# A change to a kernel

A Trainium2 kernel in raw Bass. Each change is traced through the code before it is run; then its result is given, and at the end why.

## The inputs

The reference program's inputs, by name, type and shape:

~~~text
x: float32 [3125, 256]
src: int32 [50000]
dst: int32 [50000]
edge_attr_64: float32 [50000, 64]
edge_weight: float32 [50000]
L0_gnn_W: float32 [512, 256]
L0_gnn_b: float32 [256]
L0_mix_wq: float32 [256, 256]
L0_mix_wk: float32 [256, 256]
L0_mix_wv: float32 [256, 256]
L0_mix_wo: float32 [256, 256]
L0_mix_bo: float32 [256]
L0_mix_ln_k_g: float32 [64]
L0_mix_ln_k_b: float32 [64]
L0_mix_ln_v_g: float32 [64]
L0_mix_ln_v_b: float32 [64]
L0_ffn_router_w: float32 [32, 256]
L0_ffn_router_b: float32 [32]
L0_ffn_W1: float32 [32, 256, 64]
L0_ffn_b1: float32 [32, 64]
L0_ffn_W2: float32 [32, 64, 256]
L0_ffn_b2: float32 [32, 256]
L1_gnn_W1: float32 [256, 256]
L1_gnn_b1: float32 [256]
L1_gnn_W2: float32 [256, 256]
L1_gnn_b2: float32 [256]
L1_gnn_W3: float32 [256, 256]
L1_gnn_b3: float32 [256]
L1_mix_t: float32 [4]
L1_mix_w_qkv: float32 [256, 384]
L1_mix_mem_kv: float32 [2, 4, 32, 4]
L1_mix_w_out: float32 [128, 256]
L1_mix_b_out: float32 [256]
L1_mix_g_out: float32 [256]
L1_mix_g_pre: float32 [256]
L1_ffn_attention_mask: float32 [8, 1, 1, 128]
L1_ffn_wr: float32 [256, 1]
L1_ffn_br: float32 [1]
L1_ffn_w1: float32 [256, 1024]
L1_ffn_b1: float32 [1024]
L1_ffn_w2: float32 [1024, 256]
L1_ffn_b2: float32 [256]
L2_gnn_eps: float32 []
L2_gnn_ee_w1: float32 [64, 256]
L2_gnn_ee_b1: float32 [256]
L2_gnn_ee_w2: float32 [256, 256]
L2_gnn_ee_b2: float32 [256]
L2_gnn_w1: float32 [256, 1024]
L2_gnn_b1: float32 [1024]
L2_gnn_g1: float32 [1024]
L2_gnn_be1: float32 [1024]
L2_gnn_w2: float32 [1024, 1024]
L2_gnn_b2: float32 [1024]
L2_gnn_g2: float32 [1024]
L2_gnn_be2: float32 [1024]
L2_gnn_w3: float32 [1024, 256]
L2_gnn_b3: float32 [256]
L2_gnn_bn_g: float32 [256]
L2_gnn_bn_b: float32 [256]
L2_mix_wq: float32 [256, 256]
L2_mix_bq: float32 [256]
L2_mix_wk: float32 [256, 256]
L2_mix_bk: float32 [256]
L2_mix_wv: float32 [256, 256]
L2_mix_bv: float32 [256]
L2_mix_wo: float32 [256, 256]
L2_mix_bo: float32 [256]
L2_ffn_sW1: float32 [256, 256]
L2_ffn_sb1: float32 [256]
L2_ffn_sW2: float32 [256, 128]
L2_ffn_sb2: float32 [128]
L2_ffn_sW3: float32 [128, 256]
L2_ffn_sb3: float32 [256]
L2_ffn_eW1: float32 [4, 256, 128]
L2_ffn_eb1: float32 [4, 128]
L2_ffn_eW2: float32 [4, 128, 64]
L2_ffn_eb2: float32 [4, 64]
L2_ffn_eW3: float32 [4, 64, 256]
L2_ffn_eb3: float32 [4, 256]
L2_ffn_gW: float32 [256, 4]
L2_ffn_gb: float32 [4]
L3_gnn_W_l: float32 [256, 256]
L3_gnn_b_l: float32 [256]
L3_gnn_W_r: float32 [256, 256]
L3_gnn_gamma: float32 [256]
L3_gnn_beta: float32 [256]
L3_mix_Wq: float32 [256, 256]
L3_mix_Wkv: float32 [512, 256]
L3_mix_Wproj: float32 [256, 256]
L3_mix_bproj: float32 [256]
L3_ffn_gate_w: float32 [256, 16]
L3_ffn_gate_b: float32 [16]
L3_ffn_w1: float32 [16, 256, 512]
L3_ffn_b1: float32 [16, 512]
L3_ffn_w2: float32 [16, 512, 256]
L3_ffn_b2: float32 [16, 256]
L3_ffn_gamma: float32 [256]
L3_ffn_beta: float32 [256]
~~~

## The kernel

This version passes the check below. Parts that the changes do not touch are left out, as marked.

~~~python
from contextlib import ExitStack
import numpy as np
import concourse.bass as bass
from concourse import mybir
F32, BF16, I32, I16 = mybir.dt.float32, mybir.dt.bfloat16, mybir.dt.int32, mybir.dt.int16
ALU = mybir.AluOpType
ACT = mybir.ActivationFunctionType
AX = mybir.AxisListType.X
NODES, D = 3125, 256
T, R = 25, 125
EDGES, CH = 50000, 128
BLK = 8
# ... lines 13 to 21 left out
TABLES = 4
FIVE = 5
EDIM = 64
# ... lines 25 to 44 left out
    def sb(self, name, shape, dt=F32):
        return self.stack.enter_context(self.nc.sbuf_tensor(f"{self.name}_{name}", shape, dt))
    def ps(self, name, shape, dt=F32):
        return self.stack.enter_context(self.nc.psum_tensor(f"{self.name}_{name}", shape, dt))
    def sem(self, name):
        self.sems.append(self.nc.alloc_semaphore(f"{self.name}_{name}"))
        return self.sems[-1]
    def block(self):
        return self.stack.enter_context(self.nc.Block())
def tiles(eng, body):
    with eng.Fori(0, T // 2) as i:
        body(2 * i, 0)
        body(2 * i + 1, 1)
    body(T - 1, 0)
# ... lines 59 to 92 left out
        last = k["A"][:].rearrange("p t n -> p (t n)").bitcast(I32)[:, 0:NB]
# ... lines 94 to 97 left out
        own = s.sb("own", [CH, 1])
# ... lines 99 to 101 left out
        most, before, coef = s.sb("most", [R, 1]), s.sb("before", [R, 2]), s.sb("coef", [R, 2, 7])
# ... lines 103 to 112 left out
        got = [spare[0:R, n * 3 * CH:(n + 1) * 3 * CH].bitcast(I32) for n in range(9)]
# ... lines 114 to 125 left out
        block = s.block()
# ... lines 127 to 230 left out
                dve.tensor_scalar(since[:, n, :], at["steps"], before[:, n:n + 1], None, ALU.is_ge)
                dve.tensor_scalar(tile_since[:, n, :], at["steps"][0:T, :], tile_before[:, n:n + 1], None, ALU.is_ge)
            dve.drain()
            for n in range(2):
                dve.tensor_tensor(since[:, 2 + n, :], since[:, n, :], at["steps"], ALU.mult)
                dve.tensor_tensor(tile_since[:, 2 + n, :], tile_since[:, n, :], at["steps"][0:T, :], ALU.mult)
# ... lines 237 to 294 left out
            pe.matmul(small[0:T, 3:4], at["tile_size"], first[:, 0:1], start=True, stop=True)
# ... lines 296 to 320 left out
def edges_and_counts(nc, d, k):
    LOTS = ((0, 6), (6, 6), (12, 5))
    SETS = ((0, 4, 2), (4, 4, 4), (8, 4, 7), (12, 4, 9), (16, 3, 12), (19, 3, 14), (22, 3, 16))
    NL, NS, RING, ROWS, STORED = len(LOTS), len(SETS), 6, 8, 5
# ... lines 325 to 332 left out
        w1 = s.sb("w1", [EDIM + 1, D])
# ... lines 334 to 339 left out
        earlier = s.sb("earlier", [CH, 6, CH])
# ... lines 341 to 346 left out
        S = [s.sb(f"S{b}", [CH, D])[:] for b in range(3)] + [flat_qkv[:, n * D:(n + 1) * D] for n in range(3)] + [k["fold"][:, n, :] for n in range(2)]
# ... lines 348 to 356 left out
            s.sem, ("loaded", "setup", "row_free", "lot_ready", "to_ready", "set_ready",
                    "P_ready", "P_kept", "hid_ready", "hid_kept", "S_ready", "S_kept", "sum_ready", "sum_kept", "ct_ready",
                    "ct_kept"))
# ... lines 360 to 362 left out
        block = s.block()
# ... lines 364 to 368 left out
            def fetch(at, l, q):
                a, n = LOTS[l][0] + 2 * q, min(2, LOTS[l][1] - 2 * q)
                to = slice(2 * q * CH, (2 * q + n) * CH)
                sp.dma_start(src_row[l][:, to], d["src_row"][:, bass.ds(at + a * CH, n * CH)].broadcast_to((CH, n * CH))
                             ).then_inc(row_in[l], 16)
                sp.dma_start(attr[l][:, to], d["attr"][:, bass.ds(at + a * CH, n * CH)]).then_inc(attr_in[l], 16)
# ... lines 375 to 549 left out
def rest_of_edges(nc, d, k):
    with Stage(nc, "rest") as s:
        iota_r, iota_h = s.sb("iota_r", [CH, R]), s.sb("iota_h", [CH, R], BF16)
        ahead_of, own = s.sb("ahead_of", [CH, CH]), s.sb("own", [CH, 1])
        tile_neg = s.sb("tile_neg", [128, T])
        w1 = s.sb("w1", [EDIM + 1, D])
# ... lines 556 to 561 left out
        to_dst, same, earlier = s.sb("to_dst", [CH, R]), s.sb("same", [CH, CH]), s.sb("earlier", [CH, CH])
        found, moved = s.sb("found", [CH, 1]), s.sb("moved", [CH, 1])
        row, row_q, row_i = s.sb("row", [CH, 1]), s.sb("row_q", [CH, 1]), s.sb("row_i", [CH, 1], I32)
        scatter_to = s.sb("scatter_to", [CH, 1], I32)
        place, onehot = s.sb("place", [CH, 10, R], BF16), s.sb("onehot", [CH, 10, R], BF16)
        P, S, hidden, hid_sum = s.sb("P", [R, CH]), s.sb("S", [CH, D]), s.sb("hidden", [CH, D + 1]), s.sb("hid_sum", [R, D])
# ... lines 568 to 574 left out
            s.sem, ("loaded", "setup", "fetched", "made", "P_ready", "P_kept", "hid_kept", "S_ready", "S_kept", "sum_ready",
                    "added", "to_ready", "hots", "ct_ready", "ct_kept", "landed", "stored", "started", "done"))
        block = s.block()
# ... lines 578 to 595 left out
                sp.dma_start(hid_sum[:].unsqueeze(1), k["hid_dram"][:, bass.ds(tile, 1), :]).then_inc(fetched, 16)
# ... lines 597 to 608 left out
                sp.dma_start(k["hid_dram"][:, bass.ds(tile, 1), :], hid_sum[:].unsqueeze(1)).then_inc(stored, 16)
# ... lines 610 to 631 left out
        def _(dve):
# ... lines 633 to 637 left out
            def body(i):
# ... lines 639 to 694 left out
                dve.drain().then_inc(hots, 1)
# ... lines 696 to 710 left out
        def _(act):
            act.wait_ge(setup, 1)
            def body(i):
                act.wait_ge(P_ready, 2 * i + 2)
                settle(act, started)
                act.activation(P[:], P_ps[:, 0:CH], ACT.Copy).then_inc(P_kept, 1)
# ... lines 717 to 719 left out
                act.activation(S[:], S_ps[:, 0:D], ACT.Copy).then_inc(S_kept, 1)
            every(act, body)
        @block.tensor
        def _(pe):
            pe.wait_ge(loaded, 112)
            pe.wait_ge(setup, 1)
            def body(i):
# ... lines 727 to 731 left out
                pe.matmul(hid_ps[:, 0:D], attr[:], w1[:], start=True, stop=True).then_inc(P_ready, 1)
                pe.wait_ge(P_kept, i + 1)
                settle(pe, started)
                pe.matmul(S_ps[:, 0:D], P[:], k["xn"][:, bass.ds(tile, 1), :].rearrange("p a n -> p (a n)"), start=True,
                          stop=True).then_inc(S_ready, 1)
# ... lines 737 to 739 left out
                pe.wait_ge(hots, i + 1)
                settle(pe, started)
                for l in range(5):
                    to = ct_ps[:, l * R:(l + 1) * R] if l < 4 else ct_ps4[:, 0:R]
                    for x in range(2):
                        counted = pe.matmul(to, place[:, 2 * l + x, :], onehot[:, 2 * l + x, :], start=(x == 0), stop=(x == 1),
# ... lines 746 to 759 stand in the diff
    first_in = outer.sem("first_in")
    with Stage(nc, "early") as s:
        block = s.block()
        @block.sync
        def _(sp):
            for b in range(FIVE):
                sp.dma_start(first[b], k["ct_dram"][b]).then_inc(first_in, 16)
    return first, first_in
def aggregate(nc, d, k, name, x3, first, first_in, source, factor=None, gcn=None):
    times = 3 if gcn else 1
    A, x, wide = k["A"], k["x"], D + 2
    with Stage(nc, name) as s:
# ... lines 772 to 775 left out
        based, one, rest_one, two, parts, over = map(s.sem, ("based", "one", "rest_one", "two", "parts", "over"))
# ... lines 777 to 779 left out
        if gcn:
            tail = k["xnT"][:].rearrange("p c n -> p (c n)")[:, 3 * T * CH // 2:]
            w3, mid = (tail[:, n * 2 * D:(n + 1) * 2 * D].rearrange("p (c n) -> p c n", c=2) for n in range(2))
# ... lines 783 to 785 left out
            b3, u1, u2 = (k["gates"][:, n * D:(n + 1) * D] for n in range(3))
# ... lines 787 to 790 left out
        block = s.block()
# ... lines 792 to 940 left out
    A, x, RING = k["A"], k["x"], 3
    with Stage(nc, name) as s:
        xt = [s.sb(f"xt{b}", [128, 2, R]) for b in range(RING)]
        pt = [s.ps(f"pt{b}", [128, 2, 256]) for b in range(RING)]
        out = [s.ps(f"out{b}", [R, 512]) for b in range(RING)]
        scaled, turned, xt_ready, out_ready, out_free = map(s.sem, ("scaled", "turned", "xt_ready", "out_ready", "out_free"))
        block = s.block()
        @block.scalar
        def _(act):
            for t in range(T):
                act.wait_ge(turned, t + 1)
                if t >= RING:
                    act.wait_ge(out_ready, t - RING + 1)
                act.activation(xt[t % RING][:], pt[t % RING][:, :, 0:R], ACT.Copy).then_inc(xt_ready, 1)
        @block.tensor
        def _(pe):
            def turn(t):
                pe.wait_ge(scaled, t + 1)
                if t >= RING:
                    pe.wait_ge(xt_ready, t - RING + 1)
                for c in range(2):
                    last = pe.transpose(pt[t % RING][:, c, 0:R], A[:, t, c * 128:(c + 1) * 128], k["ident"][0:R, 0:R])
                last.then_inc(turned, 1)
# ... lines 964 to 992 left out
        block = s.block()
# ... lines 994 to 1022 left out
        def _(act):
            act.wait_ge(var_ready, 1)
            act.activation(root[:], rv[:], ACT.Sqrt).then_inc(root_ready, 1)
def norm_turn(nc, d, k, name, source, rows_to, rms=False, x_in=None, xn_free=None):
    LOT = 5
# ... lines 1028 to 1034 left out
        pt = [s.ps(f"pt{b}", [128, 2, 256]) for b in range(4)]
        var_ready, root_ready, scaled, rows_ready, xr_ready, turned, pt_free = map(
            s.sem, ("var_ready", "root_ready", "scaled", "rows_ready", "xr_ready", "turned", "pt_free"))
        block = s.block()
# ... lines 1039 to 1069 left out
            def columns(i):
                for t in range(i * LOT, (i + 1) * LOT):
                    dve.wait_ge(turned, t + 1)
                    dve.tensor_copy(k["xnT"][:, :, t * R:(t + 1) * R], pt[t % 4][:, :, 0:R]).then_inc(pt_free, 1)
# ... lines 1074 to 1110 left out
def ln_sums(nc, d, k, name, wkv, heads):
    hd, G, LOT, RING = D // heads, 2 * heads, 3, 6
    lots = [(a, min(LOT, T - a)) for a in range(0, T, LOT)]
    FEW = 5
# ... lines 1115 to 1123 left out
        row, scaled = s.sb("row", [1, 2 * D]), s.sb("scaled", [128, 2, 128])
# ... lines 1125 to 1127 left out
         ranked) = map(s.sem, ("loaded", "setup", "centred", "kv_ready", "squared", "reduced", "var_ready", "root_ready", "z_ready",
                               "added", "summed", "done", "row_ready", "ranked"))
# ... lines 1130 to 1132 left out
        block = s.block()
# ... lines 1134 to 1265 left out
        bias = s.sb("bias", [R, 2 * D])
# ... lines 1267 to 1276 left out
        loaded, setup, kv_ready, kv_free, z_ready, z_free, part, root_ready, done = map(
            s.sem, ("loaded", "setup", "kv_ready", "kv_free", "z_ready", "z_free",
                    "part", "root_ready", "done"))
        block = s.block()
        @block.sync
        def _(sp):
            sp.dma_start(w[:], wkv).then_inc(loaded, 16)
            sp.dma_start(bias[:], bkv if bkv is not None else d["zero_row"]).then_inc(loaded, 16)
            sp.dma_start(gn[:], gain if gain is not None else d["zero_row"]).then_inc(loaded, 16)
            sp.dma_start(sh[:], shift if shift is not None else d["zero_row"]).then_inc(loaded, 16)
            sp.dma_start(mask[:], d["mask64"] if hd == 64 else d["mask32"]).then_inc(loaded, 16)
            sp.wait_ge(loaded, 80)
# ... lines 1289 to 1384 left out
        loaded, one, two, kept = map(s.sem, ("loaded", "one", "two", "kept"))
        block = s.block()
        dest = m1 if wq is not None else k["fold"]
        @block.sync
        def _(sp):
            sp.dma_start(woT[:], wo).then_inc(loaded, 16)
            sp.dma_start(wqs[:], wq if wq is not None else wo).then_inc(loaded, 16)
            sp.wait_ge(loaded, 32)
# ... lines 1393 to 1414 left out
def two_sources(nc, d, k, name, weight, bias, rows, finish, factors=None, zeroes=False):
# ... lines 1416 to 1418 left out
        xt = [s.sb(f"xt{b}", [128, 2, R]) for b in range(RING)]
        tmp = [s.sb(f"tmp{b}", [R, D]) for b in range(RING)]
        pt = [s.ps(f"pt{b}", [128, 2, 256]) for b in range(RING)]
        out = [s.ps(f"out{b}", [R, 512]) for b in range(RING)]
        loaded, scaled, turned, xt_ready, out_ready, out_free = map(
            s.sem, ("loaded", "scaled", "turned", "xt_ready", "out_ready", "out_free"))
        block = s.block()
# ... lines 1426 to 1459 left out
        def _(act):
            for t in range(T):
                act.wait_ge(turned, t + 1)
                if t >= RING:
                    act.wait_ge(out_ready, t - RING + 1)
                act.activation(xt[t % RING][:], pt[t % RING][:, :, 0:R], ACT.Copy).then_inc(xt_ready, 1)
# ... lines 1466 to 1484 left out
def linear_rows(nc, d, k, name, source, weight, nk, prepare, finish, n_out=D, vectors=(), temps=()):
    with Stage(nc, name) as s:
        w = s.sb("w", [128, nk, n_out])
        vec = [s.sb(f"vec{n}", [R, v[1]]) for n, v in enumerate(vectors)]
        tmp = [s.sb(f"tmp{n}", shape) for n, shape in enumerate(temps)]
        xs = [s.sb(f"xs{b}", [R, nk * 128]) for b in range(2)]
        xt = [s.sb(f"xt{b}", [128, nk, R]) for b in range(2)]
        pt = [s.ps(f"pt{b}", [128, 4, 128]) for b in range(2)]
        out = [s.ps(f"out{b}", [R, 512]) for b in range(2)]
        loaded, xs_ready, turned, xt_ready, out_ready, out_free = map(
            s.sem, ("loaded", "xs_ready", "turned", "xt_ready", "out_ready", "out_free"))
        block = s.block()
# ... lines 1497 to 1499 left out
        def _(sp):
            if in_dram:
                sp.dma_start(w[:], weight).then_inc(loaded, 16)
            for v, t in zip(vectors, vec):
                sp.dma_start(t[:], v[0]).then_inc(loaded, 16)
            sp.wait_ge(loaded, total)
        wt = w if in_dram else weight
        @block.scalar
        def _(act):
            act.wait_ge(loaded, total)
            def body(t, b):
                act.wait_ge(turned, t + 3)
                act.wait_ge(out_ready, t + 1)
                act.activation(xt[b][:], pt[b][:, 0:nk, 0:R], ACT.Copy).then_inc(xt_ready, 1)
            tiles(act, body)
        @block.tensor
        def _(pe):
# ... lines 1517 to 1519 left out
            def turn(t, b):
                pe.wait_ge(xs_ready, t + 1)
                pe.wait_ge(xt_ready, t + 1)
                for c in range(nk):
                    last = pe.transpose(pt[b][:, c, 0:R], xs[b][:, c * 128:(c + 1) * 128], k["ident"][0:R, 0:R])
                last.then_inc(turned, 1)
            def body(t, b):
                pe.wait_ge(xt_ready, t + 3)
                pe.wait_ge(out_free, t + 1)
                for c in range(nk):
                    last = pe.matmul(out[b][:, 0:n_out], xt[b][:, c, :], wt[:, c, :], start=(c == 0), stop=(c == nk - 1))
                last.then_inc(out_ready, 1)
            pe.sem_inc(xt_ready, 2)
            ahead(turn, body, False)(pe)
        @block.vector
        def _(dve):
            dve.wait_ge(loaded, total)
            dve.sem_inc(out_free, 2)
            def before(t, b):
                dve.wait_ge(turned, t + 1)
                prepare(dve, t, xs[b], vec, tmp)
                dve.drain().then_inc(xs_ready, 1)
            def body(t, b):
                dve.wait_ge(out_ready, t + 3)
                finish(dve, t, out[b][:, 0:n_out].rearrange("p (a n) -> p a n", a=1), vec, tmp)
                dve.drain().then_inc(out_free, 1)
            ahead(before, body, True)(dve)
def copy_in(source):
# ... lines 1548 to 1573 stand in the diff
        w = s.sb("w", [128, 2, n_out])
        bc = s.sb("bc", [R, n_out])
        out = [s.ps(f"out{b}", [R, 512]) for b in range(RING)]
        loaded, out_ready, out_free = map(s.sem, ("loaded", "out_ready", "out_free"))
        block = s.block()
        total = 16 * (1 + (bias is not None))
        @block.sync
        def _(sp):
            sp.dma_start(w[:], weight).then_inc(loaded, 16)
            if bias is not None:
                sp.dma_start(bc[:], bias).then_inc(loaded, 16)
            sp.wait_ge(loaded, total)
# ... lines 1586 to 1626 left out
        loaded, to_exp, exped = s.sem("loaded"), s.sem("to_exp"), s.sem("exped")
        block = s.block()
        soft = kind == "soft_two"
        @block.sync
        def _(sp):
            sp.dma_start(down[:].rearrange("p a n -> p (a n)"), d["down"][:, 32 - E:32]).then_inc(loaded, 16)
            sp.wait_ge(loaded, 16)
# ... lines 1634 to 1649 left out
            dve.tensor_copy(k["hots"][0][:, 0:T * E].rearrange("p (t e) -> p t e", e=E), one[:])
# ... lines 1651 to 1655 left out
            dve.tensor_copy(k["hots"][1][:, 0:T * E].rearrange("p (t e) -> p t e", e=E), two[:])
# ... lines 1657 to 1683 left out
def rank_gate(nc, d, k, name, keep):
    SHIFTS = (25, 18, 11, 4, 0)
# ... lines 1686 to 1879 left out
        def _(sp):
            sp.dma_start(above[:], d["above"]).then_inc(loaded, 16)
            sp.dma_start(numbers[:], d["numbers"]).then_inc(loaded, 16)
# ... lines 1883 to 1947 left out
def unsort_rows(nc, d, k, name, into, combine):
    LOT = 5
# ... lines 1950 to 1953 left out
        def _(pool):
            for t in range(T):
                for slot, to in enumerate(into):
                    pool.indirect_dma_start(to[:, t, :], None, k["result_dram"],
                                            bass.IndirectOffsetOnAxis(ap=k["pos"][:, t, slot:slot + 1], axis=0)
                                            ).then_inc(got[t // LOT], 16)
        @block.vector
        def _(dve):
            for i in range(T // LOT):
                dve.wait_ge(got[i], 16 * LOT * len(into))
                for t in range(i * LOT, (i + 1) * LOT):
                    combine(dve, t)
# ... lines 1966 to 2022 left out
            def turn(g):
                pe.wait_ge(x_in, 16 * g + 16)
                for c in range(2):
                    last = pe.transpose(pt[:, c, 0:128], xr[:, c * 128:(c + 1) * 128], k["ident"][:])
                last.then_inc(turned, 1)
# ... lines 2028 to 2125 left out
            def turn(g):
                pe.wait_ge(x_in[g % XB], 16 * (g // XB) + 16)
                if g >= 2:
                    pe.wait_ge(xT_ready, g - 1)
                for c in range(2):
                    last = pe.transpose(pt[g % 2][:, c, :], xr[g % XB][:, c * 128:(c + 1) * 128], k["ident"][:])
                last.then_inc(turned, 1)
# ... lines 2133 to 2204 left out
def softmax_keys(nc, d, k, name):
    C = 128
    with Stage(nc, name) as s:
# ... lines 2208 to 2230 left out
        def _(sp):
            for to, src in ((w, d["w_qkv"]), (g_pre, d["g_pre"]), (w_out, d["w_out"]), (mask, d["mask32"]),
                            (mem_k, d["mem_k"]), (mem_v, d["mem_v"])):
                sp.dma_start(to[:], src).then_inc(loaded, 16)
            sp.wait_ge(loaded, 96)
        @block.gpsimd
        def _(pool):
            def fetch(t, b):
                pool.wait_ge(kv_ready, t + 1)
                pool.tensor_copy(xt[b][:], k["xnT"][:, :, rows(t)]).then_inc(xt_ready, 1)
            tiles(pool, fetch)
# ... lines 2242 to 2262 left out
            def body(t, b):
                dve.wait_ge(kv_ready, t + 3)
                dve.wait_ge(used, t + 1)
                dve.tensor_copy(ks[b][:], kv_ps[b][0:R, 0:C])
                dve.tensor_copy(vs[b][:], kv_ps[b][0:R, C:2 * C])
                dve.drain().then_inc(kept, 1)
# ... lines 2269 to 2276 left out
        def _(act):
            act.wait_ge(low_ready, 1)
            act.activation(mem_e[:], mem_k[:], ACT.Exp, bias=low[:]).then_inc(mem_ready, 1)
            def body(t, b):
                act.wait_ge(kv_ready, t + 1)
                settle(act, started)
                act.activation(ke[b][:], keys[:, rows(t)], ACT.Exp, bias=low[:]).then_inc(ke_ready, 1)
            tiles(act, body)
        @block.tensor
        def _(pe):
# ... lines 2287 to 2297 left out
            pe.transpose(kv_ps[0][0:4, 0:C], mem_e[:], k["ident"][:]).then_inc(mem_turned, 1)
# ... lines 2299 to 2301 left out
            def make(t, b):
                pe.wait_ge(ke_ready, t + 1)
                pe.wait_ge(xt_ready, t + 1)
# ... lines 2305 to 2309 left out
            def add(t, b):
                pe.wait_ge(kept, t + 1)
                pe.matmul(acc[:, 0:C], vs[b][:], ks[b][:], start=False, stop=False, skip_group_check=True)
                pe.matmul(acc_sum[:, 0:1], ks[b][:], ones[:], start=False, stop=False,
                          skip_group_check=True).then_inc(used, 1)
# ... lines 2315 to 2318 left out
def batch(nc, name, sb_shapes, dve_steps, act_steps):
    with Stage(nc, name) as s:
        ts = [s.sb(f"t{n}", shape) for n, shape in enumerate(sb_shapes)]
        to_act, to_dve = s.sem("to_act"), s.sem("to_dve")
        block = s.block()
        @block.vector
        def _(dve):
            dve_steps(dve, ts, to_act, to_dve)
        @block.scalar
        def _(act):
            act_steps(act, ts, to_act, to_dve)
def mlp_ln(nc, d, k):
    H = 1024
    with Stage(nc, "mlp") as s:
        w2 = s.sb("w2", [128, 8, H])
# ... lines 2334 to 2343 stand in the diff
        stats, mv = s.sb("stats", [R, 2, 6]), s.sb("mv", [R, 2])
# ... lines 2345 to 2376 stand in the diff
                pe.wait_ge(zn_ready[layer], t + 1)
                for c in range(8):
                    last = pe.transpose(t_ps[:, c, 0:R], zn[layer][:, c * 128:(c + 1) * 128], k["ident"][0:R, 0:R])
# ... lines 2380 to 2412 stand in the diff
                act.wait_ge(inv_ready[layer], t + 1)
                act.activation(zn[layer][:], z[layer], ACT.Identity, bias=shift[layer][:],
                               scale=inv[layer][:]).then_inc(zn_ready[layer], 1)
            def relu(t, layer):
                g, be = ((g1, be1), (g2, be2))[layer]
                for c in range(8):
                    if c % 4 == 0:
# ... lines 2420 to 2441 stand in the diff
                    dve.wait_ge(h_ready[layer], 2 * t + (o + 1))
                    dve.tensor_tensor(z[layer][:, o * 512:(o + 1) * 512], h_ps[layer][:, o, :],
                                      bias[:, o * 512:(o + 1) * 512], ALU.add)
# ... lines 2445 to 2452 left out
                dve.drain()
                dve.scalar_tensor_tensor(shift[layer][:], mv[:, 0:1], -1.0, inv[layer][:], ALU.mult, ALU.mult)
# ... lines 2455 to 2473 stand in the diff
        ew1, ew2, ew3 = s.sb("ew1", [128, 4, 2, 128]), s.sb("ew2", [128, 4, 64]), s.sb("ew3", [65, 4, D])
        sb1, sb2 = s.sb("sb1", [128, 2]), s.sb("sb2", [128, 1])
# ... lines 2476 to 2479 left out
        sb3 = s.sb("sb3", [R, D])
        a_ps = [s.ps(f"a_ps{b}", [128, 512]) for b in range(2)]
        b_ps = s.ps("b_ps", [128, 512])
        o_ps = s.ps("o_ps", [R, 3, 512])
# ... lines 2484 to 2487 left out
        def _(sp):
            for to, name in ((sw1, "s_w1"), (sw2, "s_w2"), (sw3, "s_w3"), (ew1, "e_w1"), (ew2, "e_w2"), (ew3, "e_w3"),
                             (sb1, "s_b1"), (sb2, "s_b2"), (eb1, "e_b1"), (eb2, "e_b2"), (sb3, "sb3")):
                sp.dma_start(to[:], d[name]).then_inc(loaded, 16)
            sp.wait_ge(loaded, 176)
# ... lines 2493 to 2528 left out
        def _(act):
            act.wait_ge(loaded, 176)
            def group(t, g, n, p):
                for net in range(5):
                    m = 5 * n + net
                    act.wait_ge(one_ready, m + 1)
                    for o in range(2 if net == 0 else 1):
                        act.activation(h1[:, o, 0:g * R], a_ps[o][:, 0:g * R], ACT.Relu,
                                       bias=sb1[:, o:o + 1] if net == 0 else eb1[:, net - 1:net])
                    act.drain().then_inc(one_kept, 1)
                    act.wait_ge(two_ready, m + 1)
                    if net == 0:
                        act.activation(h2[:, 0:g * R], b_ps[:, 0:g * R], ACT.Relu, bias=sb2[:]).then_inc(two_kept, 1)
                    else:
                        act.activation(h2e[0:64, 0:g * R], b_ps[0:64, 0:g * R], ACT.Relu,
                                       bias=eb2[:, net - 1:net]).then_inc(two_kept, 1)
            groups(act, group)
        @block.vector
# ... lines 2547 to 2559 stand in the diff
                    dve.drain().then_inc(out_free, 1)
            groups(dve, group)
def mix_and_aggregate(nc, d, k, name, wkv, bkv, wq, bq, wo, bo, greatest, factor):
    STATIC, SLOT = 4 * FIVE, 14
    A, x, xn, xnT = k["A"], k["x"], k["xn"], k["xnT"]
    with Stage(nc, name) as s:
        flat_B = k["B"][:].rearrange("p t n -> p (t n)").bitcast(BF16)
# ... lines 2567 to 2570 left out
        w, bias, mask = s.sb("w", [128, 2, 2 * D]), s.sb("bias", [R, 2 * D]), s.sb("mask", [128, 128])
# ... lines 2572 to 2576 left out
        norm, inv = s.sb("norm", [R, 8, 1]), s.sb("inv", [R, 8, 1])
        xt = [qkv[:, b * 2 * R:(b + 1) * 2 * R].rearrange("p (c n) -> p c n", c=2) for b in range(2)]
# ... lines 2579 to 2581 left out
        pt, out = acc[2][:].rearrange("p (c n) -> p c n", c=2), acc[3:5]
        (w_in, loaded, setup, kv_ready, kv_kept, low_ready, exp_ready, z_ready, summed, added, based, one, rest_one, two, parts,
         acc_ready, acc_free, sums_done, kvT_ready, folded, fold_kept, q_ready, q_kept, q_low, q_exp, qs_ready, turned, xt_ready,
         out_ready, out_kept) = map(s.sem, (
# ... lines 2586 to 2588 left out
        first_in = [s.sem(f"first_in{g}") for g in range(5)]
# ... lines 2590 to 2597 left out
        def _(sp):
            sp.dma_start(w[:], wkv).then_inc(w_in, 16)
            sp.dma_start(bias[:], bkv if bkv is not None else d["zero_row"]).then_inc(w_in, 16)
            for g in range(5):
                part = slice(g * 5 * CH, (g + 1) * 5 * CH)
                for b in range(FIVE):
                    sp.dma_start(ct[b][:, part], k["ct_dram"][b][:, part]).then_inc(first_in[g], 16)
# ... lines 2605 to 2611 left out
            def fetch(i, b):
                sp.wait_ge(acc_ready, FIVE * i + (STATIC - FIVE + b + 1))
                sp.dma_start(ct[b], k["ct_dram"][bass.ds(FIVE * i + (STATIC + b), 1)].rearrange("a p n -> (a p) n")).then_inc(ct_in[b], 16)
# ... lines 2615 to 2746 left out
        def _(dve):
# ... lines 2748 to 2827 left out
            for n in range((STATIC - FIVE) * T):
                t, src = FIVE + n // T, n % T
                if n % SLOT == 0:
# ... lines 2831 to 2833 left out
                    if 2 <= u <= T + 1:
                        dve.wait_ge(out_ready, u - 1)
                        dve.wait_ge(based, u - 1)
# ... lines 2837 to 2859 left out
def scaled_steps(nc, d, k, name, source, func, steps, vectors=()):
    with Stage(nc, name) as s:
        vec = [s.sb(f"vec{n}", [R, v[1]]) for n, v in enumerate(vectors)]
# ... lines 2863 to 2865 left out
        def _(sp):
            for v, t in zip(vectors, vec):
                sp.dma_start(t[:], v[0]).then_inc(loaded, 16)
            if vectors:
                sp.wait_ge(loaded, 16 * len(vectors))
        @block.scalar
        def _(act):
            with act.Fori(0, T) as t:
                act.activation(source[:, bass.ds(t, 1), :].rearrange("p a n -> p (a n)"),
                               source[:, bass.ds(t, 1), :].rearrange("p a n -> p (a n)"), func,
                               bias=col(k["shift"], t), scale=col(k["scale"], t)).then_inc(scaled, 1)
        @block.vector
        def _(dve):
            if vectors:
                dve.wait_ge(loaded, 16 * len(vectors))
            with dve.Fori(0, T // 5) as i:
                dve.wait_ge(scaled, 5 * i + 5)
                to = lambda array: array[:, bass.ds(5 * i, 5), :]
                steps(dve, to(source), to, vec)
# ... lines 2885 to 2898 stand in the diff
        for n in ("rel_v", "src_v", "weight_v", "row_v", "moved_v"):
            k[n] = s.sb(n, [CH, T * SLOTS])
# ... lines 2901 to 2915 left out
    gates = k["gates"][:, 0:T * 32].rearrange("p (t e) -> p t e", e=32)
# ... lines 2917 to 2924 left out
def layer1(nc, d, k):
    x, xn, A, B = k["x"], k["xn"], k["A"], k["B"]
    def dve_steps(dve, ts, to_act, to_dve):
        dve.tensor_scalar(k["deg1"][:], k["deg"][:], 1.0, None, ALU.add)
        dve.tensor_scalar(ts[0][:], k["deg"][:], 1.0, None, ALU.max)
        dve.drain().then_inc(to_act, 1)
        dve.reciprocal(k["rdeg"][:], ts[0][:])
        dve.wait_ge(to_dve, 1)
        dve.reciprocal(k["dinv"][:], ts[1][:])
    def act_steps(act, ts, to_act, to_dve):
        act.wait_ge(to_act, 1)
        act.activation(ts[1][:], k["deg1"][:], ACT.Sqrt).then_inc(to_dve, 1)
# ... lines 2937 to 2942 left out
    def q_dve(dve, ts, to_act, to_dve):
# ... lines 2944 to 2947 left out
        dve.drain().then_inc(to_act, 1)
        dve.wait_ge(to_dve, 1)
# ... lines 2950 to 2954 left out
    def q_act(act, ts, to_act, to_dve):
        act.wait_ge(to_act, 1)
        act.activation(q, q, ACT.Exp).then_inc(to_dve, 1)
    with Stage(nc, "gcn") as s:
        first, first_in = load_first(nc, d, k, s)
# ... lines 2960 to 2964 left out
        def rms_add(dve, part, to, vec):
# ... lines 2966 to 2968 left out
            dve.tensor_tensor(part, part, to(xn), ALU.add)
            dve.drain()
            dve.tensor_tensor(to(x), to(x), part, ALU.add)
        scaled_steps(nc, d, k, "l1y", B, ACT.Identity, rms_add, vectors=[(d["m1_g"], D)])
        x3, w = s.sb("x3", [R, T, 3, D + 2], BF16), s.sb("w", [128, 2, D])
        aggregate(nc, d, k, "l1a", x3, first, first_in, xn, gcn=w)
        gcn_linear(nc, d, k, "l1w", w)
# ... lines 2976 to 2987 stand in the diff
    with Stage(nc, "eps") as s:
        raw, ready = s.sb("raw", [R, 1]), s.sem("ready")
        block = s.block()
        @block.sync
        def _(sp):
            sp.dma_start(raw[:], d["eps"]).then_inc(ready, 16)
        @block.vector
        def _(dve):
# ... lines 2996 to 3019 stand in the diff
    mix_and_aggregate(nc, d, k, "l3a", d["m3_wkv"], None, d["m3_wq"], None, d["m3_wo"], d["m3_bo"], True, None)
    def to_b(dve, t, row):
        dve.tensor_copy(B[:, t, :], row)
    two_sources(nc, d, k, "l3g", d["g3_w"], d["g3_b"], A, to_b, factors=k["rdeg"])
    row_stats(nc, d, k, "l3p", B, "norm")
    def unit(dve, part, to, vec):
# ... lines 3026 to 3029 left out
    gates = k["gates"][:, 0:T * 16].rearrange("p (t e) -> p t e", e=16)
# ... lines 3031 to 3075 left out
            def _(sp):
                sp.dma_start(out, k["x"][:]).then_inc(stored, 16)
                sp.wait_ge(stored, 16)
def lay_out(i):
    def row(v, n=R):
        return np.repeat(np.asarray(v).reshape(1, -1), n, axis=0)
    def chunks(w):
        w = np.asarray(w)
        return w.reshape(-1, 128, w.shape[1]).transpose(1, 0, 2)
    def columns(v, p=128):
        return np.asarray(v).reshape(-1, p).T
# ... lines 3087 to 3120 left out
    d = {
# ... lines 3122 to 3152 left out
        "f1_b1": columns(i["L1_ffn_b1"]),
        "f1_w2": np.asarray(i["L1_ffn_w2"]).reshape(2, 4, 128, D).transpose(0, 2, 1, 3),
        "f1_b2": row(i["L1_ffn_b2"]),
        "m2_wq": chunks(i["L2_mix_wq"]), "m2_bq": row(i["L2_mix_bq"]),
        "m2_wkv": chunks(join(i["L2_mix_wk"], i["L2_mix_wv"])),
        "m2_bkv": row(join(i["L2_mix_bk"], i["L2_mix_bv"], axis=0)),
# ... lines 3159 to 3165 stand in the diff
        "m_g2": columns(i["L2_gnn_g2"]), "m_be2": columns(i["L2_gnn_be2"]),
        "bn_g": row(i["L2_gnn_bn_g"]), "bn_b": row(i["L2_gnn_bn_b"]),
        "gW": chunks(i["L2_ffn_gW"]), "gb": row(i["L2_ffn_gb"]), "sb3": row(i["L2_ffn_sb3"]),
        "s_w1": chunks(i["L2_ffn_sW1"]), "s_w2": chunks(i["L2_ffn_sW2"]), "s_w3": i["L2_ffn_sW3"],
# ... lines 3170 to 3202 left out
~~~

## The check

Each version is built for the chip and then run in the instruction-level simulator with its race detector on. The run must end, and the outputs must be finite and agree with the reference within bounds. A version can fail by a data race, a semaphore race, a deadlock, NaN or inf, wrong values, a read of memory that it has not written, or a refusal by the build. The simulator fills memory that was never written with NaN and refuses most reads of bytes that still belong to an earlier tile.

## Change 1, to the kernel above

~~~diff
--- before.py
+++ after.py
@@ -746,14 +746,6 @@
                                             skip_group_check=True)
                 counted.then_inc(ct_ready, 1)
             every(pe, body)
-def load_hidden(nc, d, k):
-    with Stage(nc, "hidin") as s:
-        got = s.sem("got")
-        block = s.block()
-        @block.sync
-        def _(sp):
-            sp.dma_start(k["B"][:], k["hid_dram"]).then_inc(got, 16)
-            sp.wait_ge(got, 16)
 def load_first(nc, d, k, outer):
     spare = k["xnT"][0:R].rearrange("p c n -> p (c n)").bitcast(BF16)
     first = [spare[:, b * T * CH:(b + 1) * T * CH] for b in range(3)] + [outer.sb(f"first{b}", [R, T * CH], BF16)[:] for b in range(2)]
@@ -1548,26 +1540,19 @@
     def prepare(dve, t, xs, vec, tmp):
         dve.tensor_copy(xs[:].rearrange("p (a n) -> p a n", a=1), source[:, bass.ds(t, 1), :])
     return prepare
-def elementwise(nc, d, k, name, fn, vectors=(), temps=()):
+def whole_rows(nc, d, k, name, steps, vectors=()):
     with Stage(nc, name) as s:
         vec = [s.sb(f"vec{n}", [R, v[1]]) for n, v in enumerate(vectors)]
-        tmp = [[s.sb(f"tmp{n}{b}", shape) for n, shape in enumerate(temps)] for b in range(2)]
         loaded = s.sem("loaded")
         block = s.block()
         @block.sync
         def _(sp):
             for v, t in zip(vectors, vec):
                 sp.dma_start(t[:], v[0]).then_inc(loaded, 16)
-            if vectors:
-                sp.wait_ge(loaded, 16 * len(vectors))
         @block.vector
         def _(dve):
-            if vectors:
-                dve.wait_ge(loaded, 16 * len(vectors))
-            def body(t, b):
-                fn(dve, t, vec, tmp[b])
-                dve.drain()
-            tiles(dve, body)
+            dve.wait_ge(loaded, 16 * len(vectors))
+            steps(dve, vec)
 def project(nc, d, k, name, weight, n_out, into, bias=None, add=False):
     RING = 4
     with Stage(nc, name) as s:
@@ -2334,10 +2319,13 @@
         spare = k["xnT"][:].rearrange("p c n -> p (c n)")
         w1 = spare[:, 0:2 * H].rearrange("p (c n) -> p c n", c=2)
         w3 = spare[:, 2 * H:2 * H + 8 * D].rearrange("p (c n) -> p c n", c=8)
-        b1, b2, b3 = s.sb("b1", [R, H]), s.sb("b2", [R, H]), s.sb("b3", [R, 1, D])
+        b1, b2, b3, often = s.sb("b1", [R, H]), s.sb("b2", [R, H]), k["hots"][0][:, 0:D], k["hots"][0][:, D:2 * D]
         g1, be1, g2, be2 = (s.sb(n, [128, 8]) for n in ("g1", "be1", "g2", "be2"))
-        xs = k["hots"][0][:, 0:D]
-        xt = s.sb("xt", [128, 2, R])
+        ee_w, ee_b, own = s.sb("ee_w", [128, 2, D]), s.sb("ee_b", [128, 2]), s.sb("own", [128, 2])
+        hid = [k["gates"][:, n * D:(n + 1) * D] for n in range(3)]
+        columns_of = k["w_qkv"][:].rearrange("p c n -> p (c n)")
+        hidT = [columns_of[:, n * 2 * R:(n + 1) * 2 * R].rearrange("p (c n) -> p c n", c=2) for n in range(2)]
+        xt = [s.sb(f"xt{n}", [128, 2, R]) for n in range(2)]
         z = [spare[0:R, 2 * H + 8 * D + n * H:2 * H + 8 * D + (n + 1) * H] for n in range(2)]
         zn = [s.sb(f"zn{n}", [R, H]) for n in range(2)]
         hT = [s.sb(f"hT{n}", [128, 8, R]) for n in range(2)]
@@ -2345,32 +2333,62 @@
         v1, root, inv, shift = ([s.sb(f"{a}{n}", [R, 1]) for n in range(2)] for a in ("v1", "root", "inv", "shift"))
         h_ps = [s.ps(f"h_ps{n}", [R, 2, 512]) for n in range(2)]
         t_ps = s.ps("t_ps", [128, 8, 128])
-        pt = s.ps("pt", [128, 2, 256])
+        pt = s.ps("pt", [128, 4, 128])
         y_ps = s.ps("y_ps", [R, 512])
-        loaded, xs_ready, turned, xt_ready, y_ready = map(s.sem, ("loaded", "xs_ready", "turned", "xt_ready", "y_ready"))
+        (first_in, often_in, rest_in, owned, based, hid_turned, hidT_ready, summed, xt_ready, y_ready, y_kept) = map(
+            s.sem, ("first_in", "often_in", "rest_in", "owned", "based", "hid_turned", "hidT_ready", "summed", "xt_ready", "y_ready", "y_kept"))
+        w2_in = [s.sem(f"w2_in{n}") for n in range(4)]
+        hid_in = [s.sem(f"hid_in{n}") for n in range(3)]
         h_ready, var_ready, root_ready, inv_ready, zn_ready, zt_ready, hT_ready = (
             [s.sem(f"{a}{n}") for n in range(2)]
             for a in ("h_ready", "var_ready", "root_ready", "inv_ready", "zn_ready", "zt_ready", "hT_ready"))
         block = s.block()
         @block.sync
         def _(sp):
-            for to, name in ((w1, "m_w1"), (w2, "m_w2"), (w3, "m_w3"), (b1, "m_b1"), (b2, "m_b2"),
-                             (g1, "m_g1"), (be1, "m_be1"), (g2, "m_g2"), (be2, "m_be2")):
-                sp.dma_start(to[:], d[name]).then_inc(loaded, 16)
-            sp.dma_start(b3[:].rearrange("p a n -> p (a n)"), d["m_b3"]).then_inc(loaded, 16)
-            sp.wait_ge(loaded, 160)
+            def fetch(t):
+                if t >= 3:
+                    sp.wait_ge(hid_turned, t - 2)
+                sp.dma_start(hid[t % 3], k["hid_dram"][:, t, :]).then_inc(hid_in[t % 3], 16)
+            sp.dma_start(often, d["ee_b2"]).then_inc(often_in, 16)
+            for t in range(3):
+                fetch(t)
+            for to, name in ((ee_w, "ee_w2"), (ee_b, "ee_b1c")):
+                sp.dma_start(to[:], d[name]).then_inc(first_in, 16)
+            sp.dma_start(w1, d["m_w1"]).then_inc(first_in, 16)
+            for to, name in ((b1, "m_b1"), (g1, "m_g1"), (be1, "m_be1")):
+                sp.dma_start(to[:], d[name]).then_inc(first_in, 16)
+            for n in range(4):
+                sp.dma_start(w2[:, 2 * n:2 * n + 2, :], d["m_w2"][:, 2 * n:2 * n + 2, :]).then_inc(w2_in[n], 16)
+            for to, name in ((b2[:], "m_b2"), (g2[:], "m_g2"), (be2[:], "m_be2"), (b3, "m_b3")):
+                sp.dma_start(to, d[name]).then_inc(rest_in, 16)
+            sp.dma_start(w3, d["m_w3"]).then_inc(rest_in, 16)
+            for t in range(3, T):
+                fetch(t)
         @block.tensor
         def _(pe):
-            pe.wait_ge(loaded, 160)
+            def turn_hidden(t):
+                pe.wait_ge(hid_in[t % 3], 16 * (t // 3) + 16)
+                if t:
+                    pe.wait_ge(hidT_ready, t)
+                    pe.wait_ge(xt_ready, t - 1)
+                for c in range(2):
+                    last = pe.transpose(pt[:, 2 + c, 0:R], hid[t % 3][:, c * 128:(c + 1) * 128], k["ident"][0:R, 0:R])
+                last.then_inc(hid_turned, 1)
+            def sum_columns(t):
+                pe.wait_ge(based, t + 1)
+                pe.wait_ge(hidT_ready, t + 1)
+                for c in range(2):
+                    part = slice(c * 128, (c + 1) * 128)
+                    pe.matmul(pt[:, c, 0:R], k["A"][:, t, part], k["ident"][0:R, 0:R], start=True, stop=False, skip_group_check=True)
+                    for i in range(2):
+                        last = pe.matmul(pt[:, c, 0:R], ee_w[:, i, part], hidT[t % 2][:, i, :], start=False, stop=(i == 1),
+                                         skip_group_check=True)
+                last.then_inc(summed, 1)
             def first_layer(t):
-                pe.wait_ge(xs_ready, t + 1)
-                for c in range(2):
-                    last = pe.transpose(pt[:, c, 0:R], xs[:, c * 128:(c + 1) * 128], k["ident"][0:R, 0:R])
-                last.then_inc(turned, 1)
                 pe.wait_ge(xt_ready, t + 1)
                 for o in range(2):
                     for c in range(2):
-                        last = pe.matmul(h_ps[0][:, o, :], xt[:, c, :], w1[:, c, o * 512:(o + 1) * 512],
+                        last = pe.matmul(h_ps[0][:, o, :], xt[t % 2][:, c, :], w1[:, c, o * 512:(o + 1) * 512],
                                          start=(c == 0), stop=(c == 1))
                     last.then_inc(h_ready[0], 1)
             def turn(t, layer):
@@ -2380,33 +2398,52 @@
                     if c % 4 == 3:
                         last.then_inc(zt_ready[layer], 1)
             def second_layer(t):
-                turn(t, 0)
                 for o in range(2):
                     for c in range(8):
+                        if t == 0 and o == 0 and c % 2 == 0:
+                            pe.wait_ge(w2_in[c // 2], 16)
                         if o == 0:
                             pe.wait_ge(hT_ready[0], 8 * t + (c + 1))
                         last = pe.matmul(h_ps[1][:, o, :], hT[0][:, c, :], w2[:, c, o * 512:(o + 1) * 512],
                                          start=(c == 0), stop=(c == 7))
                     last.then_inc(h_ready[1], 1)
             def last_layer(t):
-                turn(t, 1)
+                if t:
+                    pe.wait_ge(y_kept, t)
                 for c in range(8):
                     pe.wait_ge(hT_ready[1], 8 * t + (c + 1))
                     last = pe.matmul(y_ps[:, 0:D], hT[1][:, c, :], w3[:, c, :], start=(c == 0), stop=(c == 7))
                 last.then_inc(y_ready, 1)
+            turn_hidden(0)
+            pe.wait_ge(first_in, 96)
+            sum_columns(0)
+            turn_hidden(1)
             first_layer(0)
-            with pe.Fori(0, T - 1) as t:
+            pe.wait_ge(rest_in, 80)
+            for t in range(T):
+                turn(t, 0)
+                if t + 1 < T:
+                    sum_columns(t + 1)
                 second_layer(t)
-                first_layer(t + 1)
+                if t + 1 < T:
+                    first_layer(t + 1)
+                turn(t, 1)
+                if t + 2 < T:
+                    turn_hidden(t + 2)
                 last_layer(t)
-            second_layer(T - 1)
-            last_layer(T - 1)
         @block.scalar
         def _(act):
-            act.wait_ge(loaded, 160)
+            act.wait_ge(first_in, 96)
+            def hidden_columns(t):
+                act.wait_ge(hid_turned, t + 1)
+                if t >= 2:
+                    act.wait_ge(summed, t - 1)
+                for c in range(2):
+                    last = act.activation(hidT[t % 2][:, c, :], pt[:, 2 + c, 0:R], ACT.Identity, bias=own[:, c:c + 1])
+                last.then_inc(hidT_ready, 1)
             def columns(t):
-                act.wait_ge(turned, t + 1)
-                act.activation(xt[:], pt[:, :, 0:R], ACT.Copy).then_inc(xt_ready, 1)
+                act.wait_ge(summed, t + 1)
+                act.activation(xt[t % 2][:], pt[:, 0:2, 0:R], ACT.Copy).then_inc(xt_ready, 1)
             def normed(t, layer):
                 act.wait_ge(var_ready[layer], t + 1)
                 act.activation(root[layer][:], v1[layer][:], ACT.Sqrt).then_inc(root_ready[layer], 1)
@@ -2420,22 +2457,27 @@
                         act.wait_ge(zt_ready[layer], 2 * t + (c // 4 + 1))
                     act.activation(hT[layer][:, c, :], t_ps[:, c, 0:R], ACT.Relu, bias=be[:, c:c + 1],
                                    scale=g[:, c:c + 1]).then_inc(hT_ready[layer], 1)
+            act.wait_ge(owned, 1)
+            hidden_columns(0)
             columns(0)
+            hidden_columns(1)
             normed(0, 0)
-            with act.Fori(0, T - 1) as t:
+            act.wait_ge(rest_in, 80)
+            for t in range(T):
                 relu(t, 0)
-                columns(t + 1)
+                if t + 1 < T:
+                    columns(t + 1)
                 normed(t, 1)
                 relu(t, 1)
-                normed(t + 1, 0)
-            relu(T - 1, 0)
-            normed(T - 1, 1)
-            relu(T - 1, 1)
+                if t + 2 < T:
+                    hidden_columns(t + 2)
+                if t + 1 < T:
+                    normed(t + 1, 0)
         @block.vector
         def _(dve):
-            dve.wait_ge(loaded, 160)
-            def fetch(t):
-                dve.tensor_copy(xs.rearrange("p (a n) -> p a n", a=1), k["A"][:, bass.ds(t, 1), :]).then_inc(xs_ready, 1)
+            def base(t):
+                dve.scalar_tensor_tensor(k["A"][:, t, :], often, k["deg1"][:, t:t + 1], k["A"][:, t, :], ALU.mult,
+                                         ALU.add).then_inc(based, 1)
             def norm(t, layer):
                 bias = (b1, b2)[layer]
                 for o in range(2):
@@ -2455,19 +2497,23 @@
                 dve.drain().then_inc(inv_ready[layer], 1)
             def result(t):
                 dve.wait_ge(y_ready, t + 1)
-                row = y_ps[:, 0:D].rearrange("p (a n) -> p a n", a=1)
-                dve.tensor_tensor(k["B"][:, bass.ds(t, 1), :], row, b3[:], ALU.add)
-                dve.drain()
-                dve.tensor_tensor(k["B"][:, bass.ds(t, 1), :], k["B"][:, bass.ds(t, 1), :], k["xn"][:, bass.ds(t, 1), :], ALU.add)
-            fetch(0)
+                dve.tensor_tensor(k["B"][:, t, :], y_ps[:, 0:D], b3, ALU.add).then_inc(y_kept, 1)
+                dve.drain()
+                dve.tensor_tensor(k["B"][:, t, :], k["B"][:, t, :], k["xn"][:, t, :], ALU.add)
+            dve.wait_ge(often_in, 16)
+            for t in range(3):
+                base(t)
+            dve.wait_ge(first_in, 96)
+            dve.tensor_scalar(own[:], ee_b[:], 0.0, None, ALU.max).then_inc(owned, 1)
             norm(0, 0)
-            with dve.Fori(0, T - 1) as t:
-                fetch(t + 1)
+            dve.wait_ge(rest_in, 80)
+            for t in range(T):
                 norm(t, 1)
-                norm(t + 1, 0)
+                if t + 1 < T:
+                    norm(t + 1, 0)
                 result(t)
-            norm(T - 1, 1)
-            result(T - 1)
+                if t + 3 < T:
+                    base(t + 3)
 def small_experts(nc, d, k, into):
     with Stage(nc, "ffn2") as s:
         sw1, sw2, sw3 = s.sb("sw1", [128, 2, 256]), s.sb("sw2", [128, 2, 128]), s.sb("sw3", [128, D])
@@ -2547,13 +2593,15 @@
         def _(dve):
             dve.memset(h2e[64:65, :], 1.0).then_inc(out_free, 1)
             dve.wait_ge(loaded, 176)
+            dve.tensor_tensor(into[:], into[:], sb3[:].unsqueeze(1).broadcast_to((R, T, D)), ALU.add)
+            dve.drain()
             def group(t, g, n, p):
                 for net in range(5):
                     dve.wait_ge(out_ready, 5 * n + net + 1)
                     for j in range(g):
                         to = into[:, bass.ds(t + j, 1), :].rearrange("p a n -> p (a n)")
                         if net == 0:
-                            dve.tensor_tensor(to, o_ps[:, j, 0:D], sb3[:], ALU.add)
+                            dve.tensor_tensor(to, o_ps[:, j, 0:D], to, ALU.add)
                         else:
                             dve.scalar_tensor_tensor(to, o_ps[:, j, 0:D], k["gates"][:, bass.ds((t + j) * 4 + (net - 1), 1)],
                                                      to, ALU.mult, ALU.add)
@@ -2885,14 +2933,6 @@
                 dve.drain()
 def col(array, t):
     return array[:, bass.ds(t, 1), :].rearrange("p a n -> p (a n)")
-def add_to_x(nc, d, k, name, relu):
-    x, A = k["x"], k["A"]
-    def dve_steps(dve, ts, to_act, to_dve):
-        if relu:
-            dve.scalar_tensor_tensor(x[:], A[:], 0.0, x[:], ALU.max, ALU.add)
-        else:
-            dve.tensor_tensor(x[:], x[:], A[:], ALU.add)
-    batch(nc, name, [], dve_steps, lambda act, ts, to_act, to_dve: act.nop())
 def layer0(nc, d, k):
     x, xn, A = k["x"], k["xn"], k["A"]
     with Stage(nc, "edges") as s:
@@ -2976,12 +3016,13 @@
     norm_turn(nc, d, k, "l1u", x, xn)
     project(nc, d, k, "l1v", d["f1_wr"], 1, k["gates"][:, 0:T].rearrange("p (t e) -> p t e", e=1), d["f1_br"])
     rank_gate(nc, d, k, "l1i", NODES // 2 - 1)
-    def gated_bias(dve, t, vec, tmp):
-        dve.scalar_tensor_tensor(A[:, bass.ds(t, 1), :], vec[0][:].unsqueeze(1), k["gates"][:, bass.ds(2 * t, 1)],
-                                 xn[:, bass.ds(t, 1), :], ALU.mult, ALU.add)
-    elementwise(nc, d, k, "l1b", gated_bias, vectors=[(d["f1_b2"], D)])
-    experts(nc, d, k, "l1e", 2, 128, 4, ACT.Gelu_apprx_tanh, d["f1_w1"], d["f1_b1"], d["f1_w2"], A)
-    add_to_x(nc, d, k, "l1z", False)
+    def gated_bias(dve, vec):
+        dve.tensor_tensor(x[:], x[:], xn[:], ALU.add)
+        dve.drain()
+        for t in range(T):
+            dve.scalar_tensor_tensor(x[:, t, :], vec[0][:], k["gates"][:, 2 * t:2 * t + 1], x[:, t, :], ALU.mult, ALU.add)
+    whole_rows(nc, d, k, "l1b", gated_bias, vectors=[(d["f1_b2"], D)])
+    experts(nc, d, k, "l1e", 2, 128, 4, ACT.Gelu_apprx_tanh, d["f1_w1"], d["f1_b1"], d["f1_w2"], x)
 def layer2(nc, d, k):
     x, xn, A, B = k["x"], k["xn"], k["A"], k["B"]
     norm_turn(nc, d, k, "l2n", x, xn)
@@ -2996,24 +3037,13 @@
             dve.wait_ge(ready, 16)
             dve.tensor_scalar(k["eps2"][:], raw[:], 2.0, None, ALU.add)
     mix_and_aggregate(nc, d, k, "l2a", d["m2_wkv"], d["m2_bkv"], d["m2_wq"], d["m2_bq"], d["m2_wo"], d["m2_bo"], False, k["eps2"][:])
-    load_hidden(nc, d, k)
-    def self_hidden(dve, t, xs, vec, tmp):
-        dve.scalar_tensor_tensor(xs[:].unsqueeze(1), vec[0][:].unsqueeze(1), 0.0, B[:, bass.ds(t, 1), :], ALU.max, ALU.add)
-    def add_messages(dve, t, out, vec, tmp):
-        dve.tensor_tensor(tmp[0][:], out, A[:, bass.ds(t, 1), :], ALU.add)
-        dve.drain()
-        dve.scalar_tensor_tensor(A[:, bass.ds(t, 1), :], vec[1][:].unsqueeze(1), k["deg1"][:, bass.ds(t, 1)], tmp[0][:],
-                                 ALU.mult, ALU.add)
-    linear_rows(nc, d, k, "l2h", B, d["ee_w2"], 2, self_hidden, add_messages,
-                vectors=[(d["ee_b1"], D), (d["ee_b2"], D)], temps=[[R, 1, D]])
     mlp_ln(nc, d, k)
     add_affine(nc, d, k, "l2b", B, d["bn_g"], d["bn_b"], True)
     norm_turn(nc, d, k, "l2u", x, xn)
     gates = k["gates"][:, 0:T * 4].rearrange("p (t e) -> p t e", e=4)
     project(nc, d, k, "l2v", d["gW"], 4, gates, d["gb"])
     gate(nc, d, k, "l2i", 4, "soft_two")
-    small_experts(nc, d, k, A)
-    add_to_x(nc, d, k, "l2z", False)
+    small_experts(nc, d, k, x)
 def layer3(nc, d, k):
     x, xn, A, B = k["x"], k["xn"], k["A"], k["B"]
     norm_turn(nc, d, k, "l3n", x, xn)
@@ -3159,7 +3189,7 @@
         "m2_wo": chunks(i["L2_mix_wo"]), "m2_bo": row(i["L2_mix_bo"]),
         "eps": row(i["L2_gnn_eps"]),
         "ee_w1": join(i["L2_gnn_ee_w1"], np.asarray(i["L2_gnn_ee_b1"]).reshape(1, -1), axis=0),
-        "ee_b1": row(i["L2_gnn_ee_b1"]), "ee_w2": chunks(i["L2_gnn_ee_w2"]), "ee_b2": row(i["L2_gnn_ee_b2"]),
+        "ee_b1c": columns(i["L2_gnn_ee_b1"]), "ee_w2": chunks(i["L2_gnn_ee_w2"]), "ee_b2": row(i["L2_gnn_ee_b2"]),
         "m_w1": chunks(i["L2_gnn_w1"]), "m_w2": chunks(i["L2_gnn_w2"]), "m_w3": chunks(i["L2_gnn_w3"]),
         "m_b1": row(i["L2_gnn_b1"]), "m_b2": row(i["L2_gnn_b2"]), "m_b3": row(i["L2_gnn_b3"]),
         "m_g1": columns(i["L2_gnn_g1"]), "m_be1": columns(i["L2_gnn_be1"]),
~~~

### Trace

1. The hunks, in order.
 - `load_hidden` is removed. It filled `k["B"]` from `hid_dram`.
 - `elementwise` becomes `whole_rows`, with one DVE body after a wait on `loaded`.
 - `mlp_ln` buffers: `often` and `b3` go to `hots[0]`, `hid` to `gates`, `hidT` to `w_qkv`. `xt` gets two slots, and `pt` becomes `[128, 4, 128]`.
 - `mlp_ln` semaphores: `loaded` splits into `first_in`, `often_in`, `rest_in`, `w2_in`, `hid_in`. New ones are `owned`, `based`, `hid_turned`, `hidT_ready`, `summed`, `y_kept`.
 - `mlp_ln` streams on SP, PE, ACT and DVE are reordered around hidden rows.
 - `small_experts` adds `sb3` to all of `into` first.
 - `add_to_x` is removed; layers 1 and 2 accumulate into `x`; `l2h` is removed; `ee_b1` becomes `ee_b1c`.

2. DMA counts. `first_in` gets ee_w, ee_b, w1, b1, g1, be1: 6 × 16 = 96, the awaited value. `rest_in` gets b2, g2, be2, b3, w3: 80, also as awaited. Each `w2_in[n]` gets one 16, and `second_layer(0)` waits at c = 0, 2, 4, 6. Every wait is for a full total, so no partial count can satisfy one.

3. The `hid` ring. Can a fetch overwrite a slot being read? `fetch(3)` waits `hid_turned >= 1`, which is transpose 0 of slot 0 finished; `fetch(24)` waits 22, tile 21 of slot 0. PE waits `hid_in[t % 3]` at 16*(t//3)+16: 16 for t=0, 32 for t=3, 144 for t=24. Only one DMA per slot semaphore is in flight. The ring closes. The row shape `hid_dram[:, t, :]` agrees with the `hid_dram[:, bass.ds(tile, 1), :]` store.

4. PSUM space. `h_ps` takes 2 × 2 banks, `t_ps` 2, `y_ps` 1, `pt` 4 × 128 × 4 = 2048 bytes, 1. The total is 8 banks, so it fits, but the hidden transposes (columns 2, 3) and the sums (columns 0, 1) now share one bank.

5. Accumulation in `pt`. For each c, the start matmul is followed by its two accumulating matmuls before the next c starts. A start clears the bank's bits, but the other columns hold finished values whose data stay. The finished sum at c=0 survives the start at c=1. The arithmetic is A^T plus ee_w^T times hidT, with hidT = hidden^T + max(ee_b, 0), matching the old `self_hidden` and `add_messages`; `base` adds `often * deg1`.

6. Bank sharing in the first trips. PE issues `turn_hidden(0)`, `sum_columns(0)`, `turn_hidden(1)`, `first_layer(0)`. ACT issues `hidden_columns(0)`, `columns(0)`, `hidden_columns(1)`. Before `sum_columns(0)`, PE waits `hidT_ready >= 1`, so ACT's read of columns 2, 3 is over. The last sum matmul raises `summed` to 1, and ACT then runs `act.activation(xt[0][:], pt[:, 0:2, 0:R], ACT.Copy)`.
 What holds `turn_hidden(1)` until that read ends? Its waits are `hid_in[1] >= 16`, `hidT_ready >= 1` (already met before `sum_columns(0)`) and `pe.wait_ge(xt_ready, t - 1)`, which is `xt_ready >= 0`. That last one is always true. So nothing orders the transposes into `pt[:, 2:4]` after ACT's read of `pt[:, 0:2]`. They follow directly on PE while `summed` releases ACT.
 The columns are disjoint, but bank and quadrants are the same. The Trainium skill's PSUM page states that a TensorE write and a ScalarE read on one bank and quadrant collide even at disjoint columns, and asks for guards by bank × quadrant.

7. The same pair in the loop. At trip t, `first_layer(t + 1)` waits `xt_ready >= t + 2`, so `columns(t + 1)` is done before `turn_hidden(t + 2)`. At t=0 that is `xt_ready >= 2` before `turn_hidden(2)`; at t=22, 24 before `turn_hidden(24)`. `sum_columns(t + 1)` waits `hidT_ready >= t + 2`, so `hidden_columns(t + 1)` is done as well. Later trips are ordered; only the prologue call is bare.

8. Deadlock. At trip t, PE's `turn(t, 0)` needs `normed(t, 0)`, issued earlier on ACT. `columns(t + 1)` needs `summed >= t + 2`, issued on PE before `second_layer(t)`. `hidden_columns(t + 2)` needs `hid_turned >= t + 3`, which PE gives before `last_layer(t)`. `last_layer(t)` needs `y_kept >= t`, from `result(t - 1)`, which needs only `norm(t, 0)` before it. No cycle appears in the printed lines.

9. DVE order. `based` reaches 3 before the loop, and `base(t + 3)` comes at trip t, so `sum_columns(t + 1)` needing `based >= t + 2` is served. `result` drains before rereading `B`. `y_ps` is now guarded by `y_kept`.
 `hidT[t % 2]` reuse waits `summed >= t - 1`, the sum of tile t-2. `xt[t % 2]` at tile t is released by `sum_columns(t)`, after `first_layer(t - 2)` in PE order; matmuls finish in program order by the Trainium skill's tensor engine page.

10. Other hunks. `gated_bias` makes x + xn, drains, then adds bias × gate per tile, replacing A plus `add_to_x`. In `small_experts`, `loaded >= 176` covers `sb3`, the in-place add is drained, and net 0 adds `to`. `B` is first written in `result`, so losing `load_hidden` leaves no stale read there. The full extents of `hots`, `gates` and `w_qkv` are on lines left out.

11. Weighing. The only fault found is step 6: the wait is one too small for the prologue, so ACT's read and PE's write of one PSUM bank are unordered at tile 0. It is met near the start of `mlp_ln`, ahead of any numerical comparison. A forecast of a PSUM bank conflict follows; the remaining doubt is whether the two accesses count as conflicting at disjoint columns.

Verdict before the run: it fails with a data race (chance of passing: 23 in 100).

### Result

The version failed with a data race.

~~~text
PsumBankConflict: PSUM bank conflict (core 0): Activation READ(mlp_pt) and the earlier PE WRITE(mlp_pt) both use PSUM bank 6, partitions 0-31, and nothing orders them: the earlier instruction is PE instruction #11818 and engine Activation is only synchronized with PE instructions through #11816.
Prior Instruction I-34152 :  PE Matmult out=[dt.float32@mlp_pt_set+384:[[512, 128], [1, 125]]] in=[dt.float32@all_ident_set:[[128, 125], [1, 125]], dt.float32@all_gates_set+384:[[800, 125], [1, 128]]] start_tensor_calc=True stop_tensor_calc=True is_transpose=True tile_size=(128, 128) tile_position=(0, 0)  update:S[mlp_hid_turned]++1
Current Instruction I-36072 : ACT Activation wait:S[mlp_summed]>=1 out=[dt.float32@mlp_xt0_set:[[250, 128], [1, 250]]] in=[dt.float32@mlp_pt_set:[[512, 128], [128, 2], [1, 125]], 0, 1, 0] func=ActivationFunctionType.Copy  update:S[mlp_xt_ready]++1
~~~

## Trying a fix

Step 6: PE #11818 is a `turn_hidden(1)` transpose, tied to ACT's `columns(0)` in PSUM bank 6; Activation is synchronized only through #11816. The new `pe.wait_ge(xt_ready, t - 1)` must count one more, to hold every `turn_hidden(t)` behind `columns(t - 1)`.

~~~diff
--- before.py
+++ after.py
@@ -2371,5 +2371,5 @@
                 if t:
                     pe.wait_ge(hidT_ready, t)
-                    pe.wait_ge(xt_ready, t - 1)
+                    pe.wait_ge(xt_ready, t)
                 for c in range(2):
                     last = pe.transpose(pt[:, 2 + c, 0:R], hid[t % 3][:, c * 128:(c + 1) * 128], k["ident"][0:R, 0:R])
~~~

`turn_hidden(1)` now waits for `xt_ready >= 1`, given by `columns(0)`, which ACT issues before `hidden_columns(1)`, so no cycle forms. In the loop `turn_hidden(t + 2)` needs `t + 2`, a count that `first_layer(t + 1)` has already awaited. No space changes. The remaining risk is a later fault that the conflict hid, chiefly a buffer borrowed from `gates`, `hots` or `w_qkv`, whose other uses lie partly on left-out lines. Chance of passing: 87 in 100.

The patched version passed the check.

The run confirms that the longer wait leaves no fault the check finds; the patched version was not run on a chip. It cures the fault by ordering the second hidden tile's transposes after ACT's read of `pt`, and gives up that overlap. In the loop it adds no order, since `first_layer(t + 1)` has already waited for the same count. A wait placed before the prologue's `turn_hidden(1)` would also do.

## Why change 1 failed

The deciding rule is on the Trainium skill's PSUM page: an ordering must cover the whole bank and quadrant, whatever columns each engine uses. By that page a chip would be harmed whenever the accesses overlap: `PSUM_COLLISION` and mostly wrong data for the reader. Before the change, `first_layer(t)` waited for `xt_ready` at `t + 1` between its own transposes and any later write to `pt`, so ACT had always finished reading.

The trace in hindsight. The forecast was right. Step 6 decided it.

Step 8 is false where it says `result(t - 1)` "needs only `norm(t, 0)` before it": `norm(t - 1, 1)` stands before it too, and `result(t - 1)` itself waits for `y_ready >= t`, from `last_layer(t - 1)`. No cycle follows, because that matmul is earlier on PE, and the patched version ran to its end.

The result settles step 11's doubt about disjoint columns. Extents in step 10 and parts of `norm` rested on left-out lines.

To carry over. When a change puts two pipeline stages into one PSUM bank, check every two accesses by different engines, reads and writes alike, that share a quadrant of that bank, prologue calls included, and evaluate each wait at its first trip for a threshold of 0.
